# A change to a kernel

A Trainium2 kernel in Tile for eight cores. Each change is traced through the code before it is run; then its result is given, and at the end why.

## The inputs

From the reference program:

~~~python
kernel_name = 'mk_vit_tower_d1_tok_img768_r4_cad461'
~~~

The reference program's inputs, by name, type and shape, before any split over the cores:

~~~text
x: bfloat16 [64, 3, 96, 96]
L0_tok_ln1_g: bfloat16 [768]
L0_tok_ln1_b: bfloat16 [768]
L0_tok_W_lin: bfloat16 [768, 192]
L0_tok_b_lin: bfloat16 [192]
L0_tok_ln2_g: bfloat16 [192]
L0_tok_ln2_b: bfloat16 [192]
L0_tok_pos_embedding: bfloat16 [1, 37, 192]
L0_tok_cls_token: bfloat16 [1, 1, 192]
L0_attn_Wq: bfloat16 [192, 512]
L0_attn_Wk: bfloat16 [192, 512]
L0_attn_Wv: bfloat16 [192, 768]
L0_attn_Wrk: bfloat16 [32, 512]
L0_attn_r_w_bias: bfloat16 [8, 64]
L0_attn_r_r_bias: bfloat16 [8, 64]
L0_attn_Wo: bfloat16 [768, 192]
L0_attn_bo: bfloat16 [192]
L0_ffn_Wg: bfloat16 [192, 8]
L0_ffn_W1: bfloat16 [8, 192, 768]
L0_ffn_b1: bfloat16 [8, 768]
L0_ffn_W2: bfloat16 [8, 768, 192]
L0_ffn_b2: bfloat16 [8, 192]
~~~

## The kernel

This version passes the check below. Parts that the changes do not touch are left out, as marked.

~~~python
import numpy as np
import concourse.bass as bass
from concourse import mybir
f32 = mybir.dt.float32
bf16 = mybir.dt.bfloat16
u32 = mybir.dt.uint32
i32 = mybir.dt.int32
f16 = mybir.dt.float16
Act = mybir.ActivationFunctionType
Alu = mybir.AluOpType
AX = mybir.AxisListType
NB, T, D = 8, 37, 192
NT = NB * T
GRP = [(0, 3), (3, 3), (6, 2)]
CAP = int(1.25 * 64 * T * 2 / 8)
NREL = 2 * T - 1
ND = 1
NS = 8 - ND
def input_shard_spec():
    return {"x": (("core_a", "core_b", "hbm"), None, None, None)}
def _consts():
    import ml_dtypes
# ... lines 23 to 36 left out
    pos = np.arange(-T + 1, T, dtype=np.float32)
# ... lines 38 to 48 left out
def kernel(tc, ins, outs):
# ... lines 50 to 55 left out
    RP = 8 * NREL
    rd = nc.dram_tensor("rel_scratch", [4, 128, RP], bf16)
    hd = nc.dram_tensor("h2_scratch", [NT, D], f32)
    nc.scalar.preload_act_table_set("natural_log_exp_and_others")
    from contextlib import ExitStack
    with ExitStack() as es:
        cp = es.enter_context(tc.sbuf_pool(name="cp", bufs=1))
        wk = es.enter_context(tc.sbuf_pool(name="wk", bufs=2))
        sm = es.enter_context(tc.sbuf_pool(name="sm", bufs=3))
# ... lines 65 to 70 left out
        def pmid(shape, dt, name):
            return pm_.tile(shape, dt, name=name)
        def persist(shape, dt, name):
            return cp.tile(shape, dt, name=name)
        def mmt(shape, name, dt=f32):
            return pp.tile(shape, dt, name=name, tag="mm", bufs=7)
        XN = [pa.tile([48, 1536], bf16, name=f"xn{c}") for c in range(3)]
        XW = [pa.tile([48, 6, 256], bf16, name=f"xw{c}") for c in range(3)]
        Wf = pa.tile([128, 2, 3, D], bf16, name="wlin")
# ... lines 80 to 82 left out
        ROWS = persist([42, D], bf16, "rows")
# ... lines 84 to 95 left out
        def xload(c, eng):
            base = x[0:1]
            eng.dma_start(out=XN[c][:], in_=bass.AP(base.tensor, base.offset + c * 9216, [[27648, NB], [1536, 6], [1, 1536]]))
# ... lines 99 to 125 left out
        MF = tc.manual_schedule(engines={mybir.EngineType.PE, mybir.EngineType.Activation, mybir.EngineType.DVE})
        MF.__enter__()
        ones = persist([128, 128], bf16, "ones")
# ... lines 129 to 133 left out
        XT = pa.tile([128, 6, NB, T], bf16, name="xtok")
        X2 = pa.tile([128, 6, NB, T], bf16, name="xsq")
        hnT = [pmid([96, 2, nb, 64], bf16, f"hnT{g}") for g, (b0, nb) in enumerate(GRP)]
        Q2 = [pmid([128, 4, nb, 64], bf16, f"q2{g}") for g, (b0, nb) in enumerate(GRP)]
        KZ = [pmid([128, 4, nb, 2, T], bf16, f"kz{g}") for g, (b0, nb) in enumerate(GRP)]
        rkZ = pmid([128, 4, 2, NREL], bf16, "rkz")
        RK = [pmid([128, 8, T], bf16, f"rk{j}") for j in range(4)]
        PP = [pmid([128, 8, 64], bf16, f"pp{j}") for j in range(4)]
        PL = persist([128, 3, 9], f32, "pl")
        xT = persist([97, 2, NT], bf16, "xT")
        GW = pa.tile([128, 6, D + 1], bf16, name="gw")
        nc.vector.memset(XT[:, :, :, 0:1], 0.0)
        nc.vector.memset(X2[:, :, :, 0:1], 0.0)
        pwarm = pp.tile([128, 512], f32, name="warm", tag="warm", bufs=1)
        def warm(k):
            for _ in range(k):
                nc.tensor.matmul(pwarm[:], lhsT=ones[:], rhs=wz[:], start=True, stop=True)
# ... lines 151 to 154 left out
        XP = []
        def xw_(c):
            nc.vector.tensor_copy(XW[c][:].rearrange("p w (a q) -> p w a q", q=16), XN[c][:].rearrange("p (a w q) -> p w a q", w=6, q=16))
        def xt_(c):
            pt = mmt([128, 12, 48], "ps_xt", bf16)
            for hh in range(2):
                for w in range(6):
                    nc.tensor.transpose(pt[:, hh * 6 + w, :], XW[c][:, w, hh * 128:hh * 128 + 128], identb[:48, :48])
            XP.append(pt)
        def xe_(c, hh, eng):
            dst = XT[:, 2 * c + hh, :, 1:T].rearrange("p b (h w) -> p b h w", w=6)
            eng(dst, XP[c][:, hh * 6:hh * 6 + 6, :].rearrange("p w (b h) -> p b h w", h=6))
        def x2_(c):
            nc.vector.tensor_tensor(out=X2[:, 2 * c:2 * c + 2], in0=XT[:, 2 * c:2 * c + 2], in1=XT[:, 2 * c:2 * c + 2], op=Alu.mult)
        def gw_(c):
            nc.vector.tensor_scalar(out=GW[:, 2 * c, 0:D], in0=Wf[:, 0, c], scalar1=Glf[:, 0, c:c + 1], scalar2=None, op0=Alu.mult)
            nc.scalar.activation(GW[:, 2 * c + 1, 0:D], Wf[:, 1, c], Act.Copy, scale=Glf[:, 1, c:c + 1])
        VC, SC = nc.vector.tensor_copy, nc.scalar.copy
# ... lines 173 to 199 left out
        identf = persist([128, 128], f32, "identf")
# ... lines 201 to 205 left out
        WgF = persist([96, 2, 8], f32, "wgf")
# ... lines 207 to 213 left out
        iota = persist([128, NT], f32, "iota")
        nc.gpsimd.iota(iota[:], pattern=[[1, NT]], base=0, channel_multiplier=0, allow_small_or_imprecise_dtypes=True)
        tri = [persist([128, NT], bf16, f"tri{g}") for g in range(3)]
        for g in range(3):
            nc.gpsimd.memset(tri[g][:], 1.0)
            nc.gpsimd.affine_select(out=tri[g][:], in_=tri[g][:], pattern=[[1, NT]], compare_op=Alu.is_gt, fill=0.0, base=-111 * g, channel_multiplier=-1)
        def rstd_of(var_ap, n, tag):
            l = sm.tile([128, 1], f32, name=f"ln_{tag}")
            nc.scalar.activation(l[:n], var_ap, Act.Ln, bias=epst[:n])
            yield
            r = sm.tile([128, 1], f32, name=f"rs_{tag}")
            ei = nc.scalar.activation(r[:n], l[:n], Act.Exp, scale=-0.5)
            if tag == "l4":
                e1s.append(ei)
            return r
        def heat(op, k=1):
            for _ in range(k):
                mm = nc.tensor.matmul(pwarm[:], lhsT=ones[:], rhs=wz[:], start=True, stop=True)
                tc.add_manual_dep(mm.ins, op.ins.name, mybir.DependencyInfo(mybir.DependencyClass.Sync, mybir.DependencyReason.DATA), reason="clock")
        def lnstats(src, n, tag):
            st = sm.tile([128, 6], f32, name=f"bs_{tag}")
            (heat if tag == 'l2' else (lambda o: None))(nc.vector.bn_stats(out=st[:n], in_=src))
            mv = sm.tile([128, 2], f32, name=f"mv_{tag}")
            yield
            nc.vector.bn_aggr(out=mv[:n], in_=st[:n])
            yield
            r = yield from rstd_of(mv[:n, 1:2], n, tag)
            return mv, r
# ... lines 242 to 244 left out
        V = [pmid([128, 768], bf16, f"v{j}") for j in range(4)]
        OT = [pmid([96, 8, nb * T], bf16, f"ot{g}") for g, (b0, nb) in enumerate(GRP)]
        RS = [pmid([128, 8, NREL], bf16, f"rs{j}") for j in range(4)]
# ... lines 248 to 250 left out
        PB = persist([111, D], f32, "pb")
        g2 = persist([111, D], f32, "g2")
        bo = persist([111, D], f32, "bo")
        def img(b):
            return (0, b) if b < 3 else (1, b - 3) if b < 6 else (2, b - 6)
        e1s = []
        def after(a, b):
            tc.add_manual_dep(a.ins, b.ins.name, mybir.DependencyInfo(mybir.DependencyClass.NoSync, mybir.DependencyReason.DATA), reason="order")
        def drive(gens):
            gens = list(gens)
            while gens:
                nxt = []
                for gen in gens:
                    try:
                        next(gen)
                        nxt.append(gen)
                    except StopIteration:
                        pass
                gens = nxt
        def delayed(gen, k):
            for _ in range(k):
                yield
            yield from gen
        def tables():
            ps = mmt([128, 4, NREL], "ps_rk")
            for m in range(4):
                nc.tensor.matmul(ps[:, m], lhsT=Wrk[:, m * 128:(m + 1) * 128], rhs=peb, start=True, stop=True)
            for c in range(2):
                nc.scalar.copy(rkZ[c * 64:c * 64 + 64, :, c, :], ps[c * 64:c * 64 + 64])
        def rows_s():
            ps = mmt([111, D], "ps_s")
            for j in range(6):
                nc.tensor.matmul(ps[:], lhsT=ones[:, 0:111], rhs=GW[:, j, 0:D], start=(j == 0), stop=(j == 5))
            nc.scalar.copy(s_bc[:], ps[:])
        def rows_c():
            ps = mmt([111, D], "ps_c")
            for j in range(6):
                nc.tensor.matmul(ps[:], lhsT=Bl[:, j % 2, j // 2:j // 2 + 1].broadcast_to([128, 111]), rhs=Wf[:, j % 2, j // 2], start=(j == 0), stop=False)
            nc.tensor.matmul(ps[:], lhsT=sel[3], rhs=ROWS[:], start=False, stop=True)
            nc.scalar.copy(c_bc[:], ps[:])
        def rows_b():
            for i, dst in enumerate((PB, g2, bo)):
                ps = mmt([111, D], "ps_row")
                nc.tensor.matmul(ps[:], lhsT=sel[i], rhs=ROWS[:], start=True, stop=True)
                nc.scalar.copy(dst[:], ps[:])
        def tok(g):
            b0, nb = GRP[g]
            n = nb * T
            ps = mmt([111, D + 4], "ps_tok")
            for j in range(6):
                nc.tensor.matmul(ps[:n, 0:D + 1], lhsT=XT[:, j, b0:b0 + nb].rearrange("p b t -> p (b t)"), rhs=GW[:, j], start=(j == 0), stop=(j == 5))
# ... lines 302 to 304 left out
            mq = sm.tile([128, 1], f32, name="mq1")
            nc.scalar.activation(mq[:n], ps[:n, D:D + 1], Act.Square, scale=1.0 / 768)
            yield
            vr = sm.tile([128, 1], f32, name="vr1")
            heat(nc.vector.scalar_tensor_tensor(out=vr[:n], in0=ps[:n, D + 2:D + 3], scalar=1.0 / 768, in1=mq[:n], op0=Alu.mult, op1=Alu.subtract))
            yield
            rs = yield from rstd_of(vr[:n], n, "l1")
            yield
            nm = sm.tile([128, 1], f32, name="nm1")
            nc.vector.scalar_tensor_tensor(out=nm[:n], in0=ps[:n, D:D + 1], scalar=-1.0 / 768, in1=rs[:n], op0=Alu.mult, op1=Alu.mult)
            yield
            t1 = wk.tile([111, D], f32, name="t1", bufs=3)
            heat(nc.vector.scalar_tensor_tensor(out=t1[:n], in0=s_bc[:n], scalar=nm[:n], in1=c_bc[:n], op0=Alu.mult, op1=Alu.add))
            yield
            y = wk.tile([111, D], f32, name="y", bufs=3)
# ... lines 320 to 322 left out
            yn = wk.tile([111, D], f32, name="yn")
            heat(nc.vector.scalar_tensor_tensor(out=yn[:n], in0=y[:n], scalar=mv[:n, 0:1], in1=g2[:n], op0=Alu.subtract, op1=Alu.mult))
            yield
            heat(nc.vector.scalar_tensor_tensor(out=h[g][:n], in0=yn[:n], scalar=rs[:n], in1=PB[:n], op0=Alu.mult, op1=Alu.add))
# ... lines 327 to 329 left out
            hn = wk.tile([111, D], bf16, name="hn")
            if g == 0:
                nb_ = sm.tile([128, 1], f32, name="nb_")
                nc.vector.scalar_tensor_tensor(out=nb_[:n], in0=mv[:n, 0:1], scalar=-1.0, in1=rs[:n], op0=Alu.mult, op1=Alu.mult)
                yield
                nc.scalar.activation(hn[:n], h[g][:n], Act.Identity, bias=nb_[:n], scale=rs[:n])
            else:
                nc.vector.tensor_scalar(out=hn[:n], in0=h[g][:n], scalar1=mv[:n, 0:1], scalar2=rs[:n], op0=Alu.subtract, op1=Alu.mult)
            yield
            pt = mmt([96, 2, 128], "ps_hT", bf16)
            for k in range(2):
                nc.tensor.transpose(pt[:, k, 0:n], hn[:n, k * 96:(k + 1) * 96], identb[:n, :n])
            nc.vector.tensor_copy(hnT[g][:, :, :, 0:T], pt[:, :, 0:n].rearrange("p k (b t) -> p k b t", t=T))
            if g == 0:
                yield
                tables()
        def q_(g, defer=False):
            b0, nb = GRP[g]
            n = nb * T
            ps = mmt([128, 4, n], "ps_q")
            for m in range(4):
                for k in range(2):
                    nc.tensor.matmul(ps[:, m], lhsT=Wq[:, k, m * 128:(m + 1) * 128], rhs=hnT[g][:, k, :, 0:T], start=(k == 0), stop=(k == 1))
            if defer:
                yield
            nc.vector.scalar_tensor_tensor(out=Q2[g][:, :, :, 0:T].rearrange("p m b t -> p (m b) t"), in0=ps[:].rearrange("p m (b t) -> p (m b) t", t=T), scalar=0.125, in1=rbf[:, 1, :].unsqueeze(2).broadcast_to([128, 4, n]), op0=Alu.mult, op1=Alu.add)
        def k_(g):
            b0, nb = GRP[g]
            n = nb * T
            ps = mmt([128, 4, n], "ps_k")
            for m in range(4):
                for k in range(2):
                    nc.tensor.matmul(ps[:, m], lhsT=Wk[:, k, m * 128:(m + 1) * 128], rhs=hnT[g][:, k, :, 0:T], start=(k == 0), stop=(k == 1))
            nc.scalar.copy(KZ[g][0:64, :, :, 0, :].rearrange("p m b t -> p (m b) t"), ps[0:64].rearrange("p m (b t) -> p (m b) t", t=T))
            nc.vector.tensor_copy(KZ[g][64:128, :, :, 1, :].rearrange("p m b t -> p (m b) t"), ps[64:128].rearrange("p m (b t) -> p (m b) t", t=T))
        def v_(j):
            hs2 = wk.tile([96, 2, 2, 64], bf16, name="hs2", bufs=4)
# ... lines 367 to 369 left out
            for u in range(2):
                ps = mmt([128, 384], "ps_v")
                for k in range(2):
                    nc.tensor.matmul(ps[:], lhsT=hs2[:, k].rearrange("p i t -> p (i t)"), rhs=Wv[:, k, u * 384:(u + 1) * 384], start=(k == 0), stop=(k == 1))
                if u == 0:
                    nc.vector.tensor_copy(V[j][:, 0:384], ps[:])
                else:
                    nc.scalar.copy(V[j][:, 384:768], ps[:])
        def rel(j):
            for u in range(2):
                ps = mmt([128, 2, 2, NREL], "ps_r")
                for i in range(2):
                    g, bi = img(2 * j + i)
# ... lines 383 to 387 left out
                if u == 0 or j == 1:
                    nc.scalar.copy(dst, srcp)
                else:
                    nc.vector.tensor_copy(dst, srcp)
            nc.sync.dma_start(out=rd[j], in_=RS[j][:].rearrange("p h r -> p (h r)"))
        def rel_back(j, half):
            for i in range(2):
                base = rd[j]
                if i != half:
                    continue
                sk = bass.AP(base.tensor, base.offset + 64 * i * RP + T - 1, [[RP - 1, T], [NREL, 8], [1, T]])
                last = (nc.sync, nc.scalar)[i].dma_start(out=RK[j][64 * i:64 * i + T], in_=sk)
            return last
# ... lines 401 to 410 left out
        MQ = tc.manual_schedule(engines={mybir.EngineType.PE, mybir.EngineType.Activation, mybir.EngineType.DVE})
# ... lines 412 to 441 left out
        S_ = [persist([111, 128, 8], bf16, f"S{g}") for g in range(3)]
        Sc = [persist([111, NS, 128], bf16, f"Sc{g}") for g in range(3)]
        iota8 = persist([111, 128, 8], f16, "iota8")
        NG = [nb * T for b0, nb in GRP]
        TS = [slice(b0 * T, b0 * T + nb * T) for b0, nb in GRP]
        def h2_(g):
            n = NG[g]
            nc.vector.tensor_tensor(out=h2[g][:n], in0=pwo[g][:n], in1=hb[g][:n], op=Alu.add)
            nc.sync.dma_start(out=hd[TS[g], :], in_=h2[g][:n])
        MV, RSD = [], []
        STT = {}
        def bs_(g):
            n = NG[g]
            st = sm.tile([128, 6], f32, name="bs_l4")
            nc.vector.bn_stats(out=st[:n], in_=h2[g][:n])
            STT[g] = st
        def mv_(g):
            n = NG[g]
            mv = sm.tile([128, 2], f32, name="mv_l4")
            nc.vector.bn_aggr(out=mv[:n], in_=STT[g][:n])
            MV.append(mv)
            l = sm.tile([128, 1], f32, name="ln_l4")
            nc.scalar.activation(l[:n], mv[:n, 1:2], Act.Ln, bias=epst[:n])
            r = sm.tile([128, 1], f32, name="rs_l4")
            e1s.append(nc.scalar.activation(r[:n], l[:n], Act.Exp, scale=-0.5))
            RSD.append(r)
        def st_(g):
            bs_(g)
            mv_(g)
        EN = {mybir.EngineType.PE, mybir.EngineType.Activation, mybir.EngineType.DVE, mybir.EngineType.Pool}
        MS = tc.manual_schedule(engines=EN)
        pwo = []
        def wo_(g):
            ps = mmt([111, D], "ps_wo")
            for hh in range(8):
                nc.tensor.matmul(ps[:NG[g]], lhsT=OT[g][:, hh, :], rhs=Wo[:, hh], start=(hh == 0), stop=(hh == 7))
            pwo.append(ps)
        Xf = []
        def xf_(g):
            n = NG[g]
            xf = wk.tile([111, D], f32, name="xf", bufs=3)
            nc.vector.tensor_scalar(out=xf[:n], in0=h2[g][:n], scalar1=MV[g][:n, 0:1], scalar2=RSD[g][:n], op0=Alu.subtract, op1=Alu.mult)
            Xf.append(xf)
        XTF = []
        def xT_(g, pt):
            n = NG[g]
            for k in range(2):
                nc.tensor.transpose(pt[:, k, 0:n], Xf[g][:n, k * 96:(k + 1) * 96], identf[:n, :n])
        def xTf_(g, pt, eng):
            n = NG[g]
            xTf = wk.tile([96, 2, 111], f32, name="xTf", bufs=3)
            eng(xTf[:, :, 0:n], pt[:, :, 0:n])
            nc.gpsimd.tensor_copy(xT[0:96, :, TS[g]], xTf[:, :, 0:n])
            XTF.append(xTf)
        SP_, SD, EX, RI, PTS = [], [], [], [], []
        def S_mm(j):
            S = mmt([128, 8, T], "S")
            for i in range(2):
                r = slice(64 * i, 64 * i + 64)
                g, bi = img(2 * j + i)
                for m in range(4):
                    o = S[r, 2 * m:2 * m + 2, :]
                    nc.tensor.matmul(o, lhsT=Q2[g][:, m, bi, :], rhs=KZ[g][:, m, bi], start=(m == 0), stop=False, skip_group_check=True)
                    nc.tensor.matmul(o, lhsT=dB[:, m:m + 1].broadcast_to([128, 64]), rhs=KZ[g][:, m, bi], start=False, stop=False, skip_group_check=True)
                nc.tensor.matmul(S[r], lhsT=identb[:, r], rhs=RK[j][:], start=False, stop=True, skip_group_check=True)
            SP_.append(S)
        def sd_(j):
            mx = sm.tile([128, 8], f32, name="mx")
            nc.vector.tensor_reduce(out=mx[:], in_=SP_[j][:], axis=AX.X, op=Alu.max)
            sd = wk.tile([128, 8, T], f32, name="sd")
            nc.vector.tensor_tensor(out=sd[:], in0=SP_[j][:], in1=mx[:].unsqueeze(2).broadcast_to([128, 8, T]), op=Alu.subtract)
            ex = wk.tile([128, 8, T], f32, name="ex")
            nc.scalar.activation(ex[:], sd[:], Act.Exp)
            EX.append(ex)
        def su_(j):
            su = sm.tile([128, 8], f32, name="su")
            nc.vector.tensor_reduce(out=su[:], in_=EX[j][:], axis=AX.X, op=Alu.add)
            ri = sm.tile([128, 8], f32, name="ri")
            nc.vector.reciprocal(ri[:], su[:])
            nc.gpsimd.tensor_tensor(out=PP[j][:, :, 0:T], in0=EX[j][:], in1=ri[:].unsqueeze(2).broadcast_to([128, 8, T]), op=Alu.mult)
        def tp_(j):
            pt = mmt([128, 8, 64], "ptp", bf16)
            for i in range(2):
                r = slice(64 * i, 64 * i + 64)
                for hh in range(8):
                    nc.tensor.transpose(pt[r, hh, :], PP[j][r, hh, :], identb[r, r])
            PT = wk.tile([128, 8, T], bf16, name="PT")
            nc.scalar.copy(PT[:], pt[:, :, 0:T])
            PTS.append(PT)
        PV = {}
        def pvm_(j):
            PV[j] = [mmt([96, 8, T], f"po{i}") for i in range(2)]
            for hh in range(8):
                for i in range(2):
                    nc.tensor.matmul(PV[j][i][:, hh], lhsT=V[j][64 * i:64 * i + T, hh * 96:(hh + 1) * 96], rhs=PTS[j][64 * i:64 * i + T, hh, :], start=True, stop=True)
        def pve_(j, i, eng):
            g, bi = img(2 * j + i)
            eng(OT[g][:, :, bi * T:(bi + 1) * T], PV[j][i][:])
        def dum(k):
            for _ in range(k):
                nc.tensor.matmul(pwarm[:], lhsT=ones[:], rhs=wz[:], start=True, stop=True)
        AC, DV = nc.scalar.copy, nc.vector.tensor_copy
        with tc.manual_schedule(engines=EN):
            nc.gpsimd.tensor_copy(iota8[:], iota1[0:111].unsqueeze(2).broadcast_to([111, 128, 8]))
            nc.gpsimd.memset(xgT[96:97], 1.0)
            for j in range(4):
                S_mm(j)
            dum(5)
            sd_(0)
            sd_(1)
            su_(0)
            sd_(2)
            tp_(0)
            su_(1)
            dum(2)
            sd_(3)
            pvm_(0)
            tp_(1)
            pve_(0, 0, AC)
            pve_(0, 1, AC)
            su_(2)
            dum(2)
            pvm_(1)
            su_(3)
            pve_(1, 0, DV)
            pve_(1, 1, DV)
            tp_(2)
            dum(2)
            tp_(3)
            pvm_(2)
            pve_(2, 0, AC)
            pve_(2, 1, DV)
            wo_(0)
            h2_(0)
            bs_(0)
            pvm_(3)
            pve_(3, 0, AC)
            mv_(0)
            pve_(3, 1, DV)
            wo_(1)
            pt0 = mmt([96, 2, 128], "ps_xT0")
            pt1 = mmt([96, 2, 128], "ps_xT1")
            wo_(2)
            h2_(1)
            bs_(1)
            xf_(0)
            mv_(1)
            h2_(2)
            bs_(2)
            xT_(0, pt0)
            xTf_(0, pt0, nc.scalar.copy)
            dum(2)
            xf_(1)
            mv_(2)
            xT_(1, pt1)
        pp_cm.__exit__(None, None, None)
        pm_cm.__exit__(None, None, None)
        pb = es.enter_context(tc.sbuf_pool(name="pb", bufs=1, reuse_waits="tile"))
        pq = es.enter_context(tc.psum_pool(name="pq", bufs=1, reuse_waits="tile"))
        def pa_t(shape, name, dt=f32):
            return pq.tile(shape, dt, name=name, tag="a", bufs=3)
        def pb_t(shape, name):
            return pq.tile(shape, f32, name=name, tag="b", bufs=1)
        def pc_t(shape, name):
            return pq.tile(shape, f32, name=name, tag="c", bufs=4)
        Hd = [pb.tile([128, 6, NT], bf16, name=f"hd{e}") for e in range(ND)]
        Hs = pb.tile([128, NS * 6, 128], bf16, name="hs")
        OB = [persist([74, 2, D], bf16, f"ob{h}") for h in range(2)]
        OUTR = [pb.tile([74, 8, 2 * D], bf16, name=f"outr{h}") for h in range(2)]
        Y = [pb.tile([128, D], bf16, name=f"y{e}") for e in range(NS)]
        TT = pb.tile([128, NS, NT], bf16, name="tt")
        C = [pb.tile([128, NT], bf16, name=f"C{q}") for q in range(27)]
        Yd = [pb.tile([74, 4, D], f32, name=f"yd{e}") for e in range(ND)]
        h2P = pb.tile([74, 2, 2, D], f32, name="h2p")
        accP = pb.tile([74, 4, D], f32, name="accp")
        Hf = pb.tile([128, 6, NT], bf16, name="hf")
        G = persist([128, 8, 27], f32, "G")
        gt3 = persist([111, 3, 8], f32, "gt3")
        OW = persist([128, NT], f32, "OW")
        Mb = persist([128, 27, 8], bf16, "Mb")
        Ga = persist([128, 8, 3], f32, "Ga")
        hsum = persist([128, 8], f32, "hsum")
        hsb = persist([128, 8], bf16, "hsb")
        fl = persist([1, 8], i32, "fl")
        fa = persist([1, 1], f32, "fa")
        fai = persist([1, 1], i32, "fai")
        wkF = persist([111, 3, 8], f32, "wkF")
        wkN = persist([111, 3, 8], bf16, "wkN")
        ws = persist([128, NS], f32, "ws")
        wkTb = persist([128, NT], bf16, "wkTb")
        nc.gpsimd.memset(wkTb[:], 0.0)
        wkP = persist([74, 4, 8], f32, "wkP")
        grp8 = [list(range(8))]
        cs6 = [slice((m // 2) * 256 + m % 2, (m // 2) * 256 + 256, 2) for m in range(6)]
        BLK = [slice(148 * (b // 2) + b % 2, 148 * (b // 2) + 148, 2) for b in range(4)]
        nc.sync.dma_start(out=h2P[:].rearrange("p h x d -> p h (x d)"), in_=hd[:, :].rearrange("(h p x) d -> p h (x d)", h=2, x=2))
        MS.__enter__()
        warm2 = pb_t([128, 512], "warm2")
        def cool(k, w=512):
            for _ in range(k):
                nc.tensor.matmul(warm2[:, 0:w], lhsT=ones[:], rhs=wz[:, 0:w], start=True, stop=True)
        def pg_(g, pg):
            n = NG[g]
            for k in range(2):
                nc.tensor.matmul(pg[:n], lhsT=XTF[g][:, k, 0:n], rhs=WgF[:, k], start=(k == 0), stop=(k == 1))
        M8, I8, TH, O12, Mk, W0, PM = [], [], [], [], [], [], []
        def top_(g, pg):
            n = NG[g]
            m8 = sm.tile([128, 8], f32, name="m8")
            nc.vector.max(out=m8[:n], in_=pg[:n])
            i8 = sm.tile([128, 8], u32, name="i8")
            nc.vector.max_index(out=i8[:n], in_max=m8[:n], in_values=pg[:n])
            df = sm.tile([128, 1], f32, name="df")
            nc.vector.tensor_tensor(out=df[:n], in0=m8[:n, 1:2], in1=m8[:n, 0:1], op=Alu.subtract)
            th = sm.tile([128, 1], f32, name="th")
            nc.scalar.activation(th[:n], df[:n], Act.Tanh, scale=0.5)
            I8.append(i8)
            TH.append(th)
        def hot_(g):
            n = NG[g]
            i8f = sm.tile([128, 2], f32, name="i8f")
            nc.vector.tensor_copy(i8f[:n], I8[g][:n, 0:2])
            o = sm.tile([128, 2, 8], f32, name="o12")
            nc.vector.tensor_tensor(out=o[:n], in0=iota[:n, 0:8].unsqueeze(1).broadcast_to([n, 2, 8]), in1=i8f[:n].unsqueeze(2).broadcast_to([n, 2, 8]), op=Alu.is_equal)
            mk = sm.tile([128, 8], bf16, name="mk")
            nc.vector.tensor_tensor(out=mk[:n], in0=o[:n, 0], in1=o[:n, 1], op=Alu.add)
            O12.append(o)
            Mk.append(mk)
            w0 = sm.tile([128, 1], f32, name="w0")
            nc.gpsimd.tensor_scalar(out=w0[:n], in0=TH[g][:n], scalar1=-0.5, scalar2=0.5, op0=Alu.mult, op1=Alu.add)
            nc.gpsimd.tensor_scalar(out=PL[:n, g, 8:9], in0=w0[:n], scalar1=0.75, scalar2=None, op0=Alu.subtract)
            nc.gpsimd.tensor_tensor(out=PL[:n, g, 0:8], in0=o[:n, 0], in1=o[:n, 1], op=Alu.add)
            W0.append(w0)
        def pos_(g, pos):
            n = NG[g]
            for gg in range(g + 1):
                nc.tensor.matmul(pos[:n, g], lhsT=tri[gg][:NG[gg], TS[g]], rhs=Mk[gg][:NG[gg]], start=(gg == 0), stop=(gg == g))
        def pm_c(g, pos):
            n = NG[g]
            pm = sm.tile([128, 8], f16, name="pm")
            nc.vector.scalar_tensor_tensor(out=pm[:n], in0=pos[:n, g], scalar=1.0, in1=Mk[g][:n], op0=Alu.add, op1=Alu.mult)
            PM.append(pm)
        def S_c(g):
            n = NG[g]
            nc.vector.tensor_tensor(out=S_[g][:n], in0=iota8[:n], in1=PM[g][:n].unsqueeze(1).broadcast_to([n, 128, 8]), op=Alu.is_equal)
        def up_d(e, ms, c0, c1):
            w = c1 - c0
            ph = pc_t([128, len(ms), w], "phd")
            for r, m in enumerate(ms):
                nc.tensor.matmul(ph[:, r], lhsT=W1[:, e, 0, cs6[m]], rhs=xT[:, 0, c0:c1], start=True, stop=False)
                nc.tensor.matmul(ph[:, r], lhsT=W1[0:96, e, 1, cs6[m]], rhs=xT[0:96, 1, c0:c1], start=False, stop=True)
            nc.scalar.activation(Hd[e][:, ms[0]:ms[-1] + 1, c0:c1], ph[:], Act.Gelu)
        def w2(e, m):
            return W2[e // 2][:, e % 2, m // 2, m % 2]
        pre = nc.scalar.preload_act_table_set("gelu_and_others")
        xTf_(1, pt1, nc.vector.tensor_copy)
        pg0 = pa_t([111, 8], "ps_g0")
        cool(1)
        pg_(0, pg0)
        xf_(2)
        for g in range(3):
            nc.gpsimd.tensor_copy(xb[g][:NG[g]], Xf[g][:NG[g]])
        pt2 = pa_t([96, 2, 128], "ps_xT2")
        pg1 = pa_t([111, 8], "ps_g1")
        cool(1)
        pg_(1, pg1)
        xT_(2, pt2)
        top_(0, pg0)
        top_(1, pg1)
        xTf_(2, pt2, nc.vector.tensor_copy)
        hot_(0)
        hot_(1)
        up_d(0, [0, 1], 0, 222)
        pg2 = pa_t([111, 8], "ps_g2")
        cool(1)
        pg_(2, pg2)
        top_(2, pg2)
        hot_(2)
        up_d(0, [2, 3], 0, 222)
        cool(1)
        pos = pb_t([111, 4, 8], "pos")
        pos_(0, pos)
        pos_(1, pos)
        pm_c(0, pos)
        pm_c(1, pos)
        up_d(0, [4, 5], 0, 222)
        for e in range(ND):
            up_d(e, list(range(6)), 222, NT)
        pos_(2, pos)
        for g in range(3):
            nc.tensor.matmul(pos[0:1, 3], lhsT=ones[:NG[g], 0:1], rhs=Mk[g][:NG[g]], start=(g == 0), stop=(g == 2))
        for e in range(1, ND):
            for q in range(3):
                up_d(e, [2 * q, 2 * q + 1], 0, 222)
        pw = pa_t([128, NT], "pw")
        for g in range(3):
            nc.tensor.transpose(pw[:, TS[g]], PL[:NG[g], g, 8:9].broadcast_to([NG[g], 128]), identf[:NG[g], :NG[g]])
        nc.scalar.copy(OW[:], pw[:])
        S_c(0)
        S_c(1)
        pm_c(2, pos)
        S_c(2)
        with tc.collective(replica_groups=grp8, shared_outs=[G[:]], sems=1) as cc:
            (recv,) = cc.sems
            cc.remote_dma_broadcast_einops(G[:], PL[:].rearrange("p a b -> p (a b)"), remote_sem=recv, repeat="R p f -> S p R f")
            cc.wait_inc(recv, 16, acquire=[G[:]])
        Gv = G[:].rearrange("p r (a b) -> p r a b", b=9)
        NA, NP = 3, 7
        NB2 = NS - 4
        def gather(p, e0, g):
            n = NG[g]
            for k in range(2):
                ne = min(4, NS - e0)
                nc.tensor.matmul(p[k][:], lhsT=xb[g][:n, k * 96:(k + 1) * 96], rhs=S_[g][:n, :, ND + e0:ND + e0 + ne].rearrange("p s e -> p e s"), start=(g == 0), stop=(g == 2))
        def flat(t):
            return t[:].rearrange("p e s -> p (e s)")
        def down_d(b):
            py = pa_t([74, D], "pyd")
            for m in range(6):
                nc.tensor.matmul(py[:], lhsT=Hd[0][:, m, BLK[b]], rhs=w2(0, m), start=(m == 0), stop=(m == 5))
            return py
        def sg_(q):
            nc.scalar.activation(C[q][:], OW[:], Act.Sign, scale=-1.0, bias=Ga[:, q // 3, q % 3:q % 3 + 1])
        def cmp(eng, q):
            eng.tensor_scalar(out=C[q][:], in0=OW[:], scalar1=Ga[:, q // 3, q % 3:q % 3 + 1], scalar2=None, op0=Alu.is_lt)
        def tt_(es_, cp_):
            ne = len(es_)
            pt = pa_t([128, 3, 298], "ptt", bf16)
            for j, i in enumerate(es_):
                for g in range(3):
                    nc.tensor.transpose(pt[:, j, g * 112:g * 112 + NG[g]], S_[g][:NG[g], :, ND + i], identb[:NG[g], :NG[g]])
            a, z = es_[0], es_[-1] + 1
            cp_(TT[:, a:z, 0:222].rearrange("p i (g t) -> p i g t", t=111), pt[:, 0:ne, 0:224].rearrange("p i (g t) -> p i g t", t=112)[:, :, :, 0:111])
            cp_(TT[:, a:z, 222:296], pt[:, 0:ne, 224:298])
        chunks = [(i, m) for i in range(NS) for m in range(6)]
        order = [0, 1, 2] + list(range(10, 16)) + [3, 4, 5, 16, 17, 18, 19, 20, 6, 7, 21, 22, 23, 8, 9, 27, 24, 25, 26]
        def pr_(i0, i1):
            for i in range(i0, i1):
                q = order[i]
                for g in range(3):
                    w = 128 if g < 2 else NG[2]
                    t0 = GRP[g][0] * T
                    nc.tensor.matmul(pr[:w, g], lhsT=ones[:, 0:w] if q == 27 else C[q][:, t0:t0 + w], rhs=hsb[:] if q == 27 else Mb[:, q], start=(i == 0 and g == 0), stop=(i == 27), skip_group_check=True)
        def down_mm(i, f=pa_t):
            py = f([128, D], "py")
            for m in range(6):
                nc.tensor.matmul(py[:], lhsT=Hs[:, i * 6 + m, :], rhs=w2(ND + i, m), start=(m == 0), stop=(m == 5))
            return py
        def up(u):
            cc_ = chunks[4 * u:4 * u + 4]
            ph = pc_t([128, 4, 128], "ph")
            for j, (i, m) in enumerate(cc_):
                e = ND + i
                ss = slice(i * 128, i * 128 + 128)
                nc.tensor.matmul(ph[:, j], lhsT=W1[:, e, 0, cs6[m]], rhs=xgT[:, 0, ss], start=True, stop=False)
                nc.tensor.matmul(ph[:, j], lhsT=W1[0:96, e, 1, cs6[m]], rhs=xgT[0:96, 1, ss], start=False, stop=True)
            nc.scalar.activation(Hs[:, 4 * u:4 * u + len(cc_), :], ph[:, 0:len(cc_)], Act.Gelu)
        gx = [pc_t([96, 4, 128], f"gx{k}") for k in range(2)]
        gy = [pc_t([96, NB2, 128], f"gy{k}") for k in range(2)]
# ... lines 801 to 803 left out
        for g in range(3):
            gather(gy, 4, g)
        nc.vector.tensor_tensor(out=Ga[:], in0=Gv[:, :, :, 8], in1=delta[:].unsqueeze(2).broadcast_to([128, 8, 3]), op=Alu.add)
        nc.gpsimd.tensor_scalar(out=Mb[:, 0:NA].rearrange("p (r a) e -> p r a e", a=3), in0=Gv[:, 0:NA // 3, :, 0:8], scalar1=0.5, scalar2=None, op0=Alu.mult)
        nc.gpsimd.tensor_copy(Mb[:, NA:24].rearrange("p (r a) e -> p r a e", a=3), Gv[:, NA // 3:8, :, 0:8])
        nc.gpsimd.tensor_copy(Mb[:, 24:27], PL[:, :, 0:8])
        for q in range(NA, NA + NP):
            cmp(nc.gpsimd, q)
        for g in range(3):
            n = NG[g]
            w1 = sm.tile([128, 1], f32, name="w1")
            nc.gpsimd.tensor_scalar(out=w1[:n], in0=TH[g][:n], scalar1=0.5, scalar2=0.5, op0=Alu.mult, op1=Alu.add)
            g1 = sm.tile([128, 8], f32, name="g1")
            nc.gpsimd.tensor_scalar(out=g1[:n], in0=O12[g][:n, 0], scalar1=W0[g][:n], scalar2=None, op0=Alu.mult)
            g2_ = sm.tile([128, 8], f32, name="g2_")
            nc.gpsimd.tensor_scalar(out=g2_[:n], in0=O12[g][:n, 1], scalar1=w1[:n], scalar2=None, op0=Alu.mult)
            nc.gpsimd.tensor_tensor(out=gt3[:n, g], in0=g1[:n], in1=g2_[:n], op=Alu.add)
        for g in range(1):
            nc.gpsimd.tensor_copy(Sc[g][:NG[g]], S_[g][:NG[g], :, ND:8].rearrange("p s e -> p e s"))
        dq = list(range(NA + NP, 24))
        sg_(0)
        cmp(nc.vector, dq[0])
        cmp(nc.vector, dq[1])
        nc.vector.tensor_copy(xgT[0:96, 0, 0:512], flat(gx[0]))
        nc.scalar.copy(xgT[0:96, 1, 0:512], flat(gx[1]))
        for q in dq[2:4]:
            cmp(nc.vector, q)
        sg_(1)
        nc.vector.tensor_copy(xgT[0:96, 0, 512:NS * 128], flat(gy[0]))
        nc.scalar.copy(xgT[0:96, 1, 512:NS * 128], flat(gy[1]))
        sg_(2)
        for q in dq[4:6]:
            cmp(nc.vector, q)
        nc.vector.tensor_reduce(out=fa[:], in_=pos[0:1, 3, ND:8], axis=AX.X, op=Alu.max)
        nc.vector.tensor_scalar(out=fl[:], in0=pos[0:1, 3], scalar1=128.0, scalar2=None, op0=Alu.is_gt)
        nc.vector.tensor_scalar(out=fai[:], in0=fa[:], scalar1=128.0, scalar2=None, op0=Alu.is_gt)
        pr = pb_t([128, 3, 8], "pr")
        nc.scalar.copy(Yd[0][:, 0], down_d(0)[:])
        up(0)
        up(1)
        up(2)
        nc.scalar.copy(Yd[0][:, 1], down_d(1)[:])
        for q in dq[6:10]:
            cmp(nc.vector, q)
        up(3)
        tt_(list(range(0, 3)), nc.vector.tensor_copy)
        up(4)
        pr_(0, 5)
# ... lines 852 to 858 left out
        for g in range(3):
            c1 = wk.tile([128, NT], f32, name="c1", bufs=3)
            nc.vector.scalar_tensor_tensor(out=c1[:], in0=OW[:], scalar=PL[:, g, 8:9], in1=tri[g][:], op0=Alu.is_equal, op1=Alu.mult)
            c1s.append(c1)
        up(6)
        tt_(list(range(3, 6)), nc.vector.tensor_copy)
        pr_(9, 12)
        up(7)
        pr_(12, 17)
        for g in range(3):
            nc.vector.scalar_tensor_tensor(out=C[24 + g][:], in0=OW[:], scalar=PL[:, g, 8:9], in1=c1s[g][:], op0=Alu.is_lt, op1=Alu.add)
        up(8)
        pr_(17, 22)
        tt_([6], nc.vector.tensor_copy)
        nc.vector.tensor_copy(Sc[2][:NG[2]], S_[2][:NG[2], :, ND:8].rearrange("p s e -> p e s"))
        up(9)
        pr_(22, 25)
        up(10)
        nc.scalar.copy(Sc[1][:NG[1]], S_[1][:NG[1], :, ND:8].rearrange("p s e -> p e s"))
        pys = [down_mm(0)]
        pr_(25, 28)
        pys.append(down_mm(1))
        for n, a in ((111, slice(0, 2)), (74, slice(2, 3))):
            nc.vector.scalar_tensor_tensor(out=wkF[:n, a], in0=pr[:n, a], scalar=float(CAP), in1=gt3[:n, a], op0=Alu.is_lt, op1=Alu.mult)
        for n, a in ((111, slice(0, 2)), (74, slice(2, 3))):
            nc.vector.tensor_copy(wkN[:n, a], wkF[:n, a])
        def down_ev(i, py):
            if i % 2:
                nc.vector.tensor_scalar(out=Y[i][:], in0=py[:], scalar1=ws[:, i:i + 1], scalar2=None, op0=Alu.mult)
            else:
                nc.scalar.activation(Y[i][:], py[:], Act.Copy, scale=ws[:, i:i + 1])
        nc.scalar.copy(Yd[0][:, 2], down_d(2)[:])
        pws = pb_t([128, NS], "pws")
        for i in range(NS):
            for g in range(3):
                nc.tensor.matmul(pws[:, i:i + 1], lhsT=Sc[g][:NG[g], i], rhs=wkN[:NG[g], g, ND + i:ND + i + 1], start=(g == 0), stop=(g == 2))
        nc.vector.tensor_copy(ws[:], pws[:])
        pys.append(down_mm(2))
        down_ev(0, pys[0])
        down_ev(1, pys[1])
        down_ev(2, pys[2])
        py3 = down_mm(3, pc_t)
        pk = pb_t([8, NT], "pkt")
        for g in range(3):
            nc.tensor.matmul(pk[:, TS[g]], lhsT=wkN[:NG[g], g], rhs=identb[:NG[g], :NG[g]], start=True, stop=True)
        nc.scalar.copy(wkTb[0:8], pk[:])
        down_ev(3, py3)
        py4 = down_mm(4, pc_t)
        down_ev(4, py4)
        nc.scalar.copy(Yd[0][:, 3], down_d(3)[:])
        pk2 = pb_t([74, 4, 8], "pkp")
        for b in range(4):
            nc.tensor.matmul(pk2[:, b], lhsT=wkTb[0:8, BLK[b]], rhs=identb[:8, :8], start=True, stop=True)
        nc.vector.tensor_copy(wkP[:], pk2[:])
        def acc_(b, y):
            nc.vector.scalar_tensor_tensor(out=accP[:, b], in0=y, scalar=wkP[:, b, 0:1], in1=h2P[:, b // 2, b % 2], op0=Alu.mult, op1=Alu.add)
# ... lines 915 to 921 left out
        def po_(b):
            nc.tensor.matmul(po[b][:], lhsT=wkTb[:, BLK[b]], rhs=b2[:], start=True, stop=False)
            for i in range(NS):
                nc.tensor.matmul(po[b][:], lhsT=TT[:, i, BLK[b]], rhs=Y[i][:], start=False, stop=(i == NS - 1))
# ... lines 926 to 930 left out
        ENG = [mybir.EngineType.PE, mybir.EngineType.Activation, mybir.EngineType.Pool]
        fv = nc.values_load(fai[0:1, 0:1], engines=ENG, min_val=0, max_val=1)
        with tc.If(fv > 0):
            pt8 = pb_t([8, NT], "pt8")
            for g in range(3):
                n = NG[g]
                ov = sm.tile([128, 8], f32, name="ov")
                nc.gpsimd.tensor_scalar(out=ov[:n], in0=PM[g][:n], scalar1=128.0, scalar2=None, op0=Alu.is_gt)
                nc.gpsimd.tensor_tensor(out=ov[:n], in0=ov[:n], in1=wkF[:n, g], op=Alu.mult)
                nc.tensor.transpose(pt8[:, TS[g]], ov[:n], identf[:n, :n])
            oT = sm.tile([8, NT], f32, name="oT", bufs=1)
            nc.scalar.copy(oT[:], pt8[:])
            pq4 = pb_t([74, 4, 8], "pq4")
            for b in range(4):
                nc.tensor.transpose(pq4[:, b], oT[:, BLK[b]], identf[:8, :8])
            oP = sm.tile([74, 4, 8], f32, name="oP", bufs=1)
            nc.scalar.copy(oP[:], pq4[:])
            for e in range(ND, 8):
                ev = nc.values_load(fl[0:1, e:e + 1], engines=ENG, min_val=0, max_val=1)
                with tc.If(ev > 0):
                    for m in range(6):
                        pf = pb_t([128, NT], "pf")
                        nc.tensor.matmul(pf[:], lhsT=W1[:, e, 0, cs6[m]], rhs=xT[:, 0, :], start=True, stop=False)
                        nc.tensor.matmul(pf[:], lhsT=W1[0:96, e, 1, cs6[m]], rhs=xT[0:96, 1, :], start=False, stop=True)
                        nc.scalar.activation(Hf[:, m, :], pf[:], Act.Gelu)
                    for b in range(4):
                        py = pb_t([74, D], "pyf")
                        for m in range(6):
                            nc.tensor.matmul(py[:], lhsT=Hf[:, m, BLK[b]], rhs=w2(e, m), start=(m == 0), stop=(m == 5))
                        yf = wk.tile([74, D], f32, name="yf")
                        nc.scalar.activation(yf[:], py[:], Act.Copy, scale=oP[:, b, e:e + 1])
                        dst = accP[:, b]
                        nc.gpsimd.tensor_tensor(out=dst, in0=dst, in1=yf[:], op=Alu.add)
        of = out[:].rearrange("(r b) t d -> r (b t) d", r=8)
        def ob_(b):
            nc.vector.tensor_tensor(out=OB[b // 2][:, b % 2], in0=po[b][:], in1=accP[:, b], op=Alu.add)
# ... lines 967 to 969 left out
        ob_(3)
        with tc.collective(replica_groups=grp8, shared_outs=[OUTR[0][:], OUTR[1][:]], sems=2) as cc:
            for h in range(2):
                cc.remote_dma_broadcast_einops(OUTR[h][:], OB[h][:].rearrange("p x d -> p (x d)"), remote_sem=cc.sems[h], repeat="R p f -> S p R f")
            for h in range(2):
                cc.wait_inc(cc.sems[h], 16, acquire=[OUTR[h][:]])
        for h in range(2):
            nc.sync.dma_start(out=of[:, 148 * h:148 * h + 148].rearrange("r (p x) d -> p r (x d)", x=2), in_=OUTR[h][:])
        MS.__exit__(None, None, None)
~~~

## The check

Each version is built for the chip and then run in the instruction-level simulator with its race detector on. The run must end, and the outputs must be finite and agree with the reference within bounds. A version can fail by a data race, a semaphore race, a deadlock, NaN or inf, wrong values, a read of memory that it has not written, or a refusal by the build. The simulator fills memory that was never written with NaN and refuses most reads of bytes that still belong to an earlier tile. Tile gives a tile its slot at its first write; tiles of one tag take their slots in the order in which the code first writes them, while other ready work may be reordered; a deadlock over slots is found when the kernel is built.

## Change 1, to the kernel above

~~~diff
--- before.py
+++ after.py
@@ -540,6 +540,23 @@
         def dum(k):
             for _ in range(k):
                 nc.tensor.matmul(pwarm[:], lhsT=ones[:], rhs=wz[:], start=True, stop=True)
+        def pg_(g, pg):
+            n = NG[g]
+            for k in range(2):
+                nc.tensor.matmul(pg[:n], lhsT=XTF[g][:, k, 0:n], rhs=WgF[:, k], start=(k == 0), stop=(k == 1))
+        M8, I8, TH, O12, Mk, W0, PM = [], [], [], [], [], [], []
+        def top_(g, pg):
+            n = NG[g]
+            m8 = sm.tile([128, 8], f32, name="m8")
+            nc.vector.max(out=m8[:n], in_=pg[:n])
+            i8 = sm.tile([128, 8], u32, name="i8")
+            nc.vector.max_index(out=i8[:n], in_max=m8[:n], in_values=pg[:n])
+            df = sm.tile([128, 1], f32, name="df")
+            nc.vector.tensor_tensor(out=df[:n], in0=m8[:n, 1:2], in1=m8[:n, 0:1], op=Alu.subtract)
+            th = sm.tile([128, 1], f32, name="th")
+            nc.scalar.activation(th[:n], df[:n], Act.Tanh, scale=0.5)
+            I8.append(i8)
+            TH.append(th)
         AC, DV = nc.scalar.copy, nc.vector.tensor_copy
         with tc.manual_schedule(engines=EN):
             nc.gpsimd.tensor_copy(iota8[:], iota1[0:111].unsqueeze(2).broadcast_to([111, 128, 8]))
@@ -576,24 +593,31 @@
             bs_(0)
             pvm_(3)
             pve_(3, 0, AC)
+            pve_(3, 1, AC)
             mv_(0)
-            pve_(3, 1, DV)
             wo_(1)
-            pt0 = mmt([96, 2, 128], "ps_xT0")
-            pt1 = mmt([96, 2, 128], "ps_xT1")
+            pt = [mmt([96, 2, 128], f"ps_xT{g}") for g in range(3)]
             wo_(2)
             h2_(1)
+            xf_(0)
             bs_(1)
-            xf_(0)
+            h2_(2)
             mv_(1)
-            h2_(2)
             bs_(2)
-            xT_(0, pt0)
-            xTf_(0, pt0, nc.scalar.copy)
-            dum(2)
+            xT_(0, pt[0])
+            xTf_(0, pt[0], nc.scalar.copy)
+            mv_(2)
+            dum(1)
+            pg0 = mmt([111, 8], "ps_g0")
+            pg_(0, pg0)
+            dum(1)
             xf_(1)
-            mv_(2)
-            xT_(1, pt1)
+            top_(0, pg0)
+            xf_(2)
+            xT_(1, pt[1])
+            pre = nc.scalar.preload_act_table_set("gelu_and_others")
+            xTf_(1, pt[1], nc.vector.tensor_copy)
+            xT_(2, pt[2])
         pp_cm.__exit__(None, None, None)
         pm_cm.__exit__(None, None, None)
         pb = es.enter_context(tc.sbuf_pool(name="pb", bufs=1, reuse_waits="tile"))
@@ -640,23 +664,6 @@
         def cool(k, w=512):
             for _ in range(k):
                 nc.tensor.matmul(warm2[:, 0:w], lhsT=ones[:], rhs=wz[:, 0:w], start=True, stop=True)
-        def pg_(g, pg):
-            n = NG[g]
-            for k in range(2):
-                nc.tensor.matmul(pg[:n], lhsT=XTF[g][:, k, 0:n], rhs=WgF[:, k], start=(k == 0), stop=(k == 1))
-        M8, I8, TH, O12, Mk, W0, PM = [], [], [], [], [], [], []
-        def top_(g, pg):
-            n = NG[g]
-            m8 = sm.tile([128, 8], f32, name="m8")
-            nc.vector.max(out=m8[:n], in_=pg[:n])
-            i8 = sm.tile([128, 8], u32, name="i8")
-            nc.vector.max_index(out=i8[:n], in_max=m8[:n], in_values=pg[:n])
-            df = sm.tile([128, 1], f32, name="df")
-            nc.vector.tensor_tensor(out=df[:n], in0=m8[:n, 1:2], in1=m8[:n, 0:1], op=Alu.subtract)
-            th = sm.tile([128, 1], f32, name="th")
-            nc.scalar.activation(th[:n], df[:n], Act.Tanh, scale=0.5)
-            I8.append(i8)
-            TH.append(th)
         def hot_(g):
             n = NG[g]
             i8f = sm.tile([128, 2], f32, name="i8f")
@@ -693,58 +700,42 @@
             nc.scalar.activation(Hd[e][:, ms[0]:ms[-1] + 1, c0:c1], ph[:], Act.Gelu)
         def w2(e, m):
             return W2[e // 2][:, e % 2, m // 2, m % 2]
-        pre = nc.scalar.preload_act_table_set("gelu_and_others")
-        xTf_(1, pt1, nc.vector.tensor_copy)
-        pg0 = pa_t([111, 8], "ps_g0")
-        cool(1)
-        pg_(0, pg0)
-        xf_(2)
+        pg1 = pa_t([111, 8], "ps_g1")
+        pg_(1, pg1)
+        xTf_(2, pt[2], nc.vector.tensor_copy)
+        hot_(0)
+        pg2 = pa_t([111, 8], "ps_g2")
+        pg_(2, pg2)
+        top_(1, pg1)
         for g in range(3):
             nc.gpsimd.tensor_copy(xb[g][:NG[g]], Xf[g][:NG[g]])
-        pt2 = pa_t([96, 2, 128], "ps_xT2")
-        pg1 = pa_t([111, 8], "ps_g1")
-        cool(1)
-        pg_(1, pg1)
-        xT_(2, pt2)
-        top_(0, pg0)
-        top_(1, pg1)
-        xTf_(2, pt2, nc.vector.tensor_copy)
-        hot_(0)
+        top_(2, pg2)
         hot_(1)
         up_d(0, [0, 1], 0, 222)
-        pg2 = pa_t([111, 8], "ps_g2")
-        cool(1)
-        pg_(2, pg2)
-        top_(2, pg2)
         hot_(2)
         up_d(0, [2, 3], 0, 222)
-        cool(1)
         pos = pb_t([111, 4, 8], "pos")
         pos_(0, pos)
         pos_(1, pos)
         pm_c(0, pos)
         pm_c(1, pos)
+        pos_(2, pos)
+        for g in range(3):
+            nc.tensor.matmul(pos[0:1, 3], lhsT=ones[:NG[g], 0:1], rhs=Mk[g][:NG[g]], start=(g == 0), stop=(g == 2))
         up_d(0, [4, 5], 0, 222)
-        for e in range(ND):
-            up_d(e, list(range(6)), 222, NT)
-        pos_(2, pos)
-        for g in range(3):
-            nc.tensor.matmul(pos[0:1, 3], lhsT=ones[:NG[g], 0:1], rhs=Mk[g][:NG[g]], start=(g == 0), stop=(g == 2))
-        for e in range(1, ND):
-            for q in range(3):
-                up_d(e, [2 * q, 2 * q + 1], 0, 222)
-        pw = pa_t([128, NT], "pw")
-        for g in range(3):
-            nc.tensor.transpose(pw[:, TS[g]], PL[:NG[g], g, 8:9].broadcast_to([NG[g], 128]), identf[:NG[g], :NG[g]])
-        nc.scalar.copy(OW[:], pw[:])
+        up_d(0, list(range(6)), 222, NT)
         S_c(0)
+        pm_c(2, pos)
         S_c(1)
-        pm_c(2, pos)
         S_c(2)
         with tc.collective(replica_groups=grp8, shared_outs=[G[:]], sems=1) as cc:
             (recv,) = cc.sems
             cc.remote_dma_broadcast_einops(G[:], PL[:].rearrange("p a b -> p (a b)"), remote_sem=recv, repeat="R p f -> S p R f")
             cc.wait_inc(recv, 16, acquire=[G[:]])
+        pw = pa_t([128, NT], "pw")
+        for g in range(3):
+            nc.tensor.transpose(pw[:, TS[g]], PL[:NG[g], g, 8:9].broadcast_to([NG[g], 128]), identf[:NG[g], :NG[g]])
+        nc.scalar.copy(OW[:], pw[:])
         Gv = G[:].rearrange("p r (a b) -> p r a b", b=9)
         NA, NP = 3, 7
         NB2 = NS - 4
~~~

### Trace

1. The diff, hunk by hunk.
 - Hunk 1: `pg_`, the lists `M8 … PM` and `top_` move above the manual block, text unchanged.
 - Hunk 2: `pve_(3, 1, …)` moves from DVE to ACT and before `mv_(0)`. Three `ps_xT` tiles come from tag "mm" (7 banks). `pg0` moves from `pa_t` to "mm". `xf_`, `h2_`, `bs_`, `mv_` are reordered. `top_(0)`, the gelu table preload, `xTf_(1)` and `xT_(2)` enter the first block, and `dum(2)` becomes two `dum(1)`.
 - Hunk 3: the old definitions go.
 - Hunk 4: every `cool` call goes. `pg_(1)` precedes `xTf_(2, pt[2], …)`. `pos_(2)` and the count matmuls move before `up_d(0, [4, 5], …)`. `pm_c(2)` moves before `S_c(1)`. `pw`/`OW` move after the collective.

2. List indices, run by hand.
 - `MV` and `RSD` are appended by `mv_(0)`, `mv_(1)`, `mv_(2)`, in that order. `xf_(0)` follows `mv_(0)`, `xf_(1)` follows `mv_(2)`, and `xf_(2)` follows that.
 - `STT` is a dict, and each `bs_(g)` precedes its `mv_(g)`: bs0, mv0, bs1, mv1, bs2, mv2.
 - `pwo` gets entries from `wo_(0)`, `wo_(1)`, `wo_(2)`, all before `h2_(1)` and `h2_(2)`.
 - `XTF`: `xTf_(0)` precedes `pg_(0)`, `xTf_(1)` precedes `pg_(1)`, and `xTf_(2)` precedes `pg_(2)`.
 - `I8` and `TH` are filled by top 0, 1, 2; `hot_(0)` follows `top_(0)`, `hot_(1)` follows `top_(2)`, and `hot_(2)` comes last.
 - `PM` is filled 0, 1, 2; each `S_c(g)` comes after its `pm_c(g)`. No index is read before it exists.

3. Are new names bound? `pg_` and `top_` use `NG`, `WgF`, `sm` and the lists, all set earlier. `pt` inside `tp_` and `tt_` is a function local, so the list `pt` is not shadowed for `xTf_(2, pt[2], …)`. The old `pt0`, `pt1`, `pt2` have no printed reader left.

4. Rotating SBUF tiles. `m8`, `i8`, `df` and `th` are made three times in `sm` (bufs 3); `xf` and `xTf` are made three times with `bufs=3`. A `th` stays live until the late `w1` computation, but there is no fourth `th`. Moving the calls adds no tile.

5. The "mm" slots, seven of them. First writes from `tp_(2)` on are: ptp2, ptp3, po2 (two), wo0, po3 (two), wo1, wo2, xT0, pg0, xT1, xT2. By wo2 the ptp and po2 readers are already issued, and `h2_(0)` has freed wo0.
 At xT0 the live tiles are at most wo1, wo2 and po3's two, which ACT reads with nothing ahead of them that needs xT0. At xT2, the last, at most pg0, xT1 and xT2 are needed at once. Nothing here must wait for a later instruction.

6. Is there a cycle among the engines in the first block?
 - PE: `wo_(2)`, `xT_(0)`, `dum`, `pg_(0)`, `dum`, `xT_(1)`, `xT_(2)`.
 - DVE: `h2_(1)`, `xf_(0)`, `bs_(1)`, `h2_(2)`, `bn_aggr` 1, `bs_(2)`, `bn_aggr` 2, `xf_(1)`, `top_(0)`, `xf_(2)`, `xTf_(1)`.
 - ACT: Ln/Exp 0, Ln/Exp 1, copy of xT0, Ln/Exp 2, Tanh, preload.
 `top_(0)` waits for `pg_(0)`, which waits for the ACT copy, which waits for `xT_(0)`, which waits for `xf_(0)`. Then `xf_(2)` feeds `xT_(2)`. The chain runs forward on every queue.

7. Tanh now comes before `preload_act_table_set("gelu_and_others")`, with the ln/exp set active. Would it read a missing table entry? The Trainium skill's ScalarE page says a missing function gives a wrong result without a fault, but also that a back-end pass puts a load before every activation that needs one. At worst this adds a switch, and the explicit preload follows. Later Tanh calls stand where they stood relative to it.

8. The pool hand-over is the serious question. `pt[2]` belongs to `pp`, which closes at `pp_cm.__exit__`, yet `xTf_(2, pt[2], nc.vector.tensor_copy)` reads it after `pg_(1, pg1)` has written a tile of `pq`. `pp` holds 7 + 1 banks and `pq` 3 + 1 + 4, so the same eight. The old code also read `pt1` after the exit, but before any `pq` write.
 Suppose pg1's bank is the one of `pt[2]`. `pq` is opened with `reuse_waits="tile"`, and a tile's release depends on all its accessors, `xTf_(2)` among them. So `pg_(1)` on PE waits for that DVE copy.
 The copy waits for `xT_(2)`, which precedes `pg_(1)` on PE, and its DVE predecessors are `xTf_(1)` and `xf_(2)`; none needs pg1. The wait is satisfiable. Tag "a" also has three slots while `pt[2]` holds only one bank. How the builder records an accessor traced after the pool's exit is not printed, so some risk remains.

9. `warm2 = pb_t([128, 512], "warm2")` remains with no printed writer. A slot is given at the first write, so the unwritten tile takes none. Could `cool` be called in a left-out line? With tag "b" at `bufs=1`, a use after `pos` in the passing kernel would have kept warm2 alive past the first write of `pos`, which needs that slot on the same PE queue. Hence no such later call is plausible.

10. Accumulation in `pos`. `pos_(0)`, `pos_(1)`, `pos_(2)` and the count group each run from start to stop before the next begins. The PSUM page says a starting matmul clears bits and not data, over the bank, so completed sums survive. `pm_c(0)` and `pm_c(1)` read the bank on DVE before `pos_(2)` writes it, and same-bank accesses within a tile are serialised between engines. The count group needs `Mk[2]`, made by `hot_(2)` earlier.

11. `up_d(0, …, 0, 222)` reads `xT` columns of g 0 and 1; `up_d(0, list(range(6)), 222, NT)` reads g 2. All three Pool copies are issued by `xTf_(2)`, ahead of them. With `ND = 1`, the removed loop over `range(1, ND)` was empty and the other ran once. Each `phd` has 444 floats, within one bank.

12. `pw` after the collective: the transposes read `PL[…, 8:9]`, and the broadcast only reads `PL`. Both follow the Pool writes in `hot_`. `OW` is written before its first printed reader, `sg_(0)`. Line group 801–803 is left out, next to the first two gather outputs; it is not guessed at. In tag "a", pg1, pg2, pw fill three slots, and `down_d(0)` gets the next when `top_(1)` has read pg1.

13. Pool order: the `xT` copies, `hot_(0)`, three `xb` copies, `hot_(1)`, `hot_(2)`. The `xb` copies need `Xf[2]`, which DVE produced before `xTf_(2)`. None needs a later Pool instruction. `pve_(3, 1, AC)` reads PSUM on ACT, which is legal.

14. Weighing: no fault is established. The riskiest new access is the read of `pt[2]` after `pq` has begun to write. `reuse_waits="tile"` together with the forward order `xT_(2)`, `xTf_(2)` closes it, and the unwritten `warm2` comes second. The forecast is a pass; should it fail, a slot deadlock or a race at the pool hand-over would be met first.

Verdict before the run: it passes the check (chance of passing: 77 in 100).

### Result

The version passed the check.

## Why change 1 passed

A near version deadlocked:

~~~text
concourse.bass_interp.DeadlockException: Deadlock detected!
Tile pm_1328 (needed by I-1329, InstTensorScalarPtr from kernel.py::689) is waiting for a slot of tag 'pm' (without tag= or offset=, a tile's tag is its name) of pool 'sm' (bufs=3); all of that tag's slots are held by pm_1281, pm_1283, pm_1312.
If the tiles on a line above must be live at the same time, raise bufs= for their tag or give some of them another tag.
Core 0, ins I-1330, InstTensorTensor from kernel.py::693 deadlocked waiting for instruction I-1329, InstTensorScalarPtr from kernel.py::689 to start in instruction I-1330
[cut]
~~~

From that version to this one:

~~~diff
--- before.py
+++ after.py
@@ -737,12 +737,4 @@
             nc.tensor.transpose(pw[:, TS[g]], PL[:NG[g], g, 8:9].broadcast_to([NG[g], 128]), identf[:NG[g], :NG[g]])
         nc.scalar.copy(OW[:], pw[:])
-        S_c(0)
-        S_c(1)
-        pm_c(2, pos)
-        S_c(2)
-        with tc.collective(replica_groups=grp8, shared_outs=[G[:]], sems=1) as cc:
-            (recv,) = cc.sems
-            cc.remote_dma_broadcast_einops(G[:], PL[:].rearrange("p a b -> p (a b)"), remote_sem=recv, repeat="R p f -> S p R f")
-            cc.wait_inc(recv, 16, acquire=[G[:]])
         Gv = G[:].rearrange("p r (a b) -> p r a b", b=9)
         NA, NP = 3, 7
~~~

The easiest place to break was the move of `pm_c(2, pos)` and the `S_c` calls ahead of `pw`. `pm = sm.tile([128, 8], f16, name="pm")` is a tag with three slots, since `sm` has `bufs=3`. All three tiles stay live until the overflow block: `in0=PM[g][:n]` in the `tc.If(fv > 0)` block reads `PM[0]` to `PM[2]`.

This version calls `pm_c` exactly three times, for g = 0, 1, 2. Taking out the old copies behind `nc.scalar.copy(OW[:], pw[:])` keeps it so.

The near version kept those copies. Its second `pm_c(2, pos)` is a fourth tile, pm_1328, first written by I-1329. The message names pm_1281, pm_1283 and pm_1312 as the holders. I-1330, very likely the second `S_c(2)`, stands behind I-1329 on DVE. The readers that would free the slots sit in the overflow block, whose flag `fai` DVE computes later still, so nothing can move.

The rule, from the message and the code: a tag cannot hold more tiles live at once than its `bufs`. The near version never became a program, so nothing reached a chip.

The trace in hindsight. One detail of step 12 is false: the first printed reader of `OW` is `cmp(nc.gpsimd, q)`, which stands before `sg_(0)`. The write of `OW` precedes both, so the step's conclusion holds. The forecast was right, though the count that the near version broke was never made: step 4 goes through `m8`, `i8`, `df`, `th`, `xf` and `xTf` but leaves out `pm`, and step 2 checks only that `PM` is filled before it is read. Three calls against `bufs=3`, with readers in the overflow block, is the missing line. Steps 5, 6 and 8 decided the pass, and recounting agrees: seven "mm" slots, eight banks in each pool. The result settles for the checker the open doubt of step 8, the read of `pt[2]` after the pool's exit, and that of step 9 about the unwritten `warm2`. Steps 9 and 12 touch left-out lines; step 9 infers their content, soundly, from the `bufs=1` tag.

To carry over. When a change moves calls that allocate tiles, confirm that the old copies are gone, and count the calls per tag against `bufs`, including the readers far below, such as those in a conditional block, that keep each tile live.
